# A change to a kernel

A Trainium2 kernel in raw Bass. Each change is traced through the code before it is run; then its result is given, and at the end why.

## The inputs

From the reference program:

~~~python
kernel_name = 'mk_audio_tower_d1_tok_audfeat768_r4_e4d5e6'
~~~

The reference program's inputs, by name, type and shape:

~~~text
x: float32 [128, 256, 192]
L0_tok_W_w: float32 [192, 192]
L0_tok_W_b: float32 [192]
L0_tok_b: float32 [192]
L0_tok_V_w: float32 [1, 192]
L0_tok_V_b: float32 [1]
L0_tok_P_w: float32 [192, 192]
L0_tok_P_b: float32 [192]
L0_attn_w_qkv: float32 [576, 192]
L0_attn_w_proj: float32 [192, 192]
L0_attn_b_proj: float32 [192]
L0_ffn_router_w: float32 [192, 4]
L0_ffn_router_b: float32 [4]
L0_ffn_w1: float32 [4, 192, 192]
L0_ffn_b1: float32 [4, 192]
L0_ffn_w2: float32 [4, 192, 192]
L0_ffn_b2: float32 [4, 192]
~~~

## The kernel

This version passes the check below. Parts that the changes do not touch are left out, as marked.

~~~python
import numpy as np
import concourse.bass as bass
from concourse import mybir
from contextlib import ExitStack
F32 = mybir.dt.float32
F16 = mybir.dt.float16
BF16 = mybir.dt.bfloat16
ALU = mybir.AluOpType
ACT = mybir.ActivationFunctionType
AX = mybir.AxisListType
C = 192
CA, CB = 128, 64
NT = 128
NP = 127
S = 256
HEADS, GRP, QUAD = 8, 2, 4
G8 = C // HEADS // 3
SCALE = float(C // HEADS) ** -0.5
# ... lines 19 to 24 left out
def seen(count):
    return max(count, 0) if isinstance(count, int) else count
def within(x, n):
    return not isinstance(x, int) or 0 <= x < n
# ... lines 29 to 38 left out
def setup(nc, t, dram):
    with ExitStack() as ctx:
        sb = lambda name, shape, dt: ctx.enter_context(nc.sbuf_tensor(name, shape, dt))
        sem = lambda name: ctx.enter_context(nc.semaphore(name))
# ... lines 43 to 52 left out
        loads += [(b2f[:, :], dram["b2"]),
# ... lines 54 to 56 left out
                  (t.brouter[:, :], dram["brouter"]), (t.b1[:, :], dram["b1"]),
# ... lines 58 to 90 left out
        def _(dve):
# ... lines 92 to 99 left out
            for name, _, a, b in splits:
                for src, k in ((a, 0), (b, 2)):
                    hi, lo = t.split[name][k], t.split[name][k + 1]
                    nc.vector.tensor_tensor(lo[:, :], src[:, :], hi[:, :], ALU.subtract)
            nc.vector.tensor_tensor(t.b2_lo[:, :], b2f[:, :], t.b2_hi[:, :], ALU.subtract)
def tokenize(nc, t, dram, NB):
    NG = NB // G
    with ExitStack() as ctx:
        sb = lambda name, shape, dt=F32: ctx.enter_context(nc.sbuf_tensor(name, shape, dt))
        ps = lambda name, shape, dt=F32: ctx.enter_context(nc.psum_tensor(name, shape, dt))
        sem = lambda name: ctx.enter_context(nc.semaphore(name))
# ... lines 111 to 114 left out
        score = sb("score", [128, 2, G, 4])
# ... lines 116 to 152 left out
        def _(sp):
            xt_d, xn_d = dram["xt"], dram["xn"]
            def load_xt(g, par):
                if within(g, NG):
                    sp.wait_ge(pe_a, seen(g * G - 4))
                    for dst, lo, hi in ((xt_a[:, par], 0, CA), (xt_b[0:CB, par], CA, C)):
                        src = xt_d[bass.ds(g, 1), :, lo:hi, :].rearrange("g b c s -> c (g b) s")
# ... lines 160 to 172 left out
        def _(pe):
            pe.wait_ge(ones, 3)
            def body(i, par, half):
                for k in range(G):
# ... lines 177 to 186 left out
                    if k == 0 and within(i - 1, NG):
                        pe.wait_ge(dve_score, seen(i * G))
                        nc.tensor.matmul(p_down[:, 0:2 * G], t.below[:, :], score[:, 1 - par, :, 0:2],
# ... lines 190 to 195 left out
                    if within(u, NB):
# ... lines 197 to 200 left out
                        for odd in range(2):
                            nc.tensor.matmul(pt[two][:, 0:128], xn[:, par, k, odd * C:odd * C + CA], band[:, two, odd, :],
                                             start=(odd == 0), stop=(odd == 1), skip_group_check=True)
                        for odd in range(2):
                            last = nc.tensor.matmul(pt[two][0:CB, 128:256], xn[:, par, k, odd * C + CA:(odd + 1) * C], band[:, two, odd, :],
                                                    start=(odd == 0), stop=(odd == 1), skip_group_check=True)
# ... lines 207 to 216 left out
        def _(act):
            def body(i, par, half):
                for k in range(G):
# ... lines 220 to 224 left out
                    if k == 1 and within(i - 1, NG):
                        act.wait_ge(dve_shifted, seen(i))
                        nc.scalar.activation(expo[:, :, :], shifted[:, :, :], ACT.Exp).then_inc(act_exp, 1)
# ... lines 228 to 239 left out
        def _(dve):
# ... lines 241 to 243 left out
            def softmax(i, par, step):
# ... lines 245 to 247 left out
                if step == 0:
                    dve.wait_ge(pe_down, seen(i))
                    nc.vector.tensor_copy(score[:, par, :, 2:4], p_down[:, 0:2 * G].rearrange("p (b l) -> p b l", l=2))\
                        .then_inc(dve_right, 1)
                    dve.wait_ge(dve_right, seen(i))
                    nc.vector.tensor_reduce(least[:, :], score[:, par, :, :], AX.X, ALU.max, negate=True).then_inc(dve_least, 1)
                    dve.wait_ge(dve_least, seen(i))
                    nc.vector.tensor_tensor(shifted[:, :, :], score[:, par, :, :],
                                            least[:, :].unsqueeze(2).broadcast_to([128, G, 4]), ALU.add).then_inc(dve_shifted, 1)
                elif step == 1:
                    dve.wait_ge(act_exp, seen(i))
                    nc.vector.tensor_reduce(total[:, :], expo[:, :, :], AX.X, ALU.add).then_inc(dve_total, 1)
# ... lines 260 to 268 left out
            def body(i, par, half):
                for k in range(G):
                    n, two = i * G + k, k % 2
                    if within(n, NB):
                        dve.wait_ge(act_tanh, seen(n + 1))
                        for odd in range(2):
                            last = nc.vector.tensor_tensor_reduce(out=tanhs[:, two, odd * C:(odd + 1) * C], in0=tanhs[:, two, odd * C:(odd + 1) * C],
                                                                  in1=t.vw[:, :], scale=1.0, scalar=t.vb[:, 0:1], op0=ALU.mult,
                                                                  op1=ALU.add, accum_out=score[:, par, k, odd:odd + 1])
# ... lines 278 to 287 left out
                            last = nc.vector.scalar_tensor_tensor(out=band[:, 1 - two, odd, :], in0=t.below[:, :],
                                                                  scalar=weight_up[:, up, kk, odd:odd + 1],
                                                                  in1=diag[:, 1 - two, odd, :], op0=ALU.mult, op1=ALU.add)
                        last.then_inc(dve_band, 1)
                    u = n - 2 * G - 1
                    if within(u, NB):
                        dve.wait_ge(act_h, seen(u + 1))
                        nc.vector.bn_stats(t.stats[:, bass.ds(u * 6, 6)], t.h[:, bass.ds(u * C, C)]).then_inc(dve_stats, 1)
            loop(dve, body)
        @block.gpsimd
        def _(pool):
            def body(i, par, half):
                for k in range(G):
                    n, two = i * G + k, k % 2
                    u = n - 2 * G + 1
                    if within(u, NB):
                        up, kk = (par, k + 1) if k < G - 1 else (1 - par, 0)
                        if k == G - 1:
                            pool.wait_ge(dve_weight, seen(i))
                        pool.wait_ge(dve_band, seen(u - 1))
                        nc.gpsimd.tensor_tensor(diag[:, 1 - two, :, :], t.ident[:, :].unsqueeze(1).broadcast_to([128, 2, 128]),
                                                weight[:, up, kk, 0:2].unsqueeze(2).broadcast_to([128, 2, 128]), ALU.mult)\
                            .then_inc(pool_diag, 1)
            loop(pool, body)
def norm_terms(nc, t, NB, name):
    with ExitStack() as ctx:
        sb = lambda n, shape: ctx.enter_context(nc.sbuf_tensor(name + n, shape, F32))
        step, var_made, root_made = (ctx.enter_context(nc.semaphore(name + n)) for n in ("step", "var_made", "root_made"))
        mean, gap, sq, var = (sb(x, [128, NB]) for x in ("mean", "gap", "sq", "var"))
        st = t.stats[:, 0:6 * NB].rearrange("p (b s) -> p b s", s=6)
        block = ctx.enter_context(nc.Block())
        @block.vector
        def _(dve):
            nc.vector.tensor_tensor(mean[:, :], st[:, :, 1], st[:, :, 4], ALU.add)
            nc.vector.tensor_tensor(gap[:, :], st[:, :, 1], st[:, :, 4], ALU.subtract)
            nc.vector.tensor_tensor(var[:, :], st[:, :, 2], st[:, :, 5], ALU.add).then_inc(step, 1)
            dve.wait_ge(step, 1)
            nc.vector.tensor_tensor(sq[:, :], gap[:, :], gap[:, :], ALU.mult)
            nc.vector.tensor_scalar(var[:, :], var[:, :], 1.0 / C, EPS, ALU.mult, ALU.add).then_inc(step, 1)
            dve.wait_ge(step, 2)
            nc.vector.scalar_tensor_tensor(out=var[:, :], in0=sq[:, :], scalar=0.25, in1=var[:, :],
                                           op0=ALU.mult, op1=ALU.add).then_inc(var_made, 1)
            dve.wait_ge(root_made, 1)
            nc.vector.scalar_tensor_tensor(out=t.shift[:, 0:NB], in0=mean[:, :], scalar=-0.5, in1=t.rstd[:, 0:NB],
                                           op0=ALU.mult, op1=ALU.mult)
        @block.gpsimd
        def _(pool):
            pool.wait_ge(var_made, 1)
            nc.gpsimd.tensor_tensor(t.rstd[:, 0:NB], var[:, :], t.half[:, 0:NB], ALU.pow).then_inc(root_made, 1)
def attend(nc, t, NB):
    with ExitStack() as ctx:
        sb = lambda name, shape, dt=F32: ctx.enter_context(nc.sbuf_tensor(name, shape, dt))
        ps = lambda name, shape, dt=F32: ctx.enter_context(nc.psum_tensor(name, shape, dt))
        sem = lambda name: ctx.enter_context(nc.semaphore(name))
        M = 3
        hn = sb("hn", [128, 256])
        x_hi = sb("x_hi", [128, 2, 128], F16)
        x_lo = sb("x_lo", [128, 128], F16)
        qn = sb("qn", [128, M, 3, HEADS, 32], F16)
        kn = sb("kn", [128, M, 3, HEADS, 32], F16)
        vn = sb("vn", [128, M, 3, HEADS, 32])
        kt = sb("kt", [128, M, GRP, 3, 128], F16)
        qt = sb("qt", [128, M, GRP, 2, 128], F16)
        qm = sb("qm", [128, M, GRP, 3, 128], F16)
        top4 = sb("top4", [128, M, HEADS, 4])
        top1 = sb("top1", [128, M, HEADS])
        probs = sb("probs", [128, HEADS, 768])
        ot = sb("ot", [128, 3, 128])
        inv = sb("att_inv", [128, GRP, 3, QUAD])
        att = sb("att", [128, 256])
        y_hi = sb("y_hi", [128, 2, 128], F16)
        y_lo = sb("y_lo", [128, 128], F16)
        p_max = [ps("p_max0", [128, 4, 128]), ps("p_max1", [128, 4, 128])]
        p_max5 = ps("p_max5", [128, 4, 128])
        p_s = [ps("p_s0", [128, 4, 128]), ps("p_s1", [128, 4, 128])]
        p_s5 = ps("p_s5", [128, 4, 128])
        p_o = ps("p_o", [128, 4, 128])
        p_x = ps("p_x", [128, 512])
        p_x16 = p_x[:, :].bitcast(F16)
        consts = sem("consts")
# ... lines 368 to 381 stand in the diff
        dve_inv = [sem(f"dve_inv{g}") for g in range(GRP)]
        dve_att = [sem(f"dve_att{g}") for g in range(GRP)]
        pe_att, act_y, dve_y = sem("pe_attt"), sem("act_y"), sem("dve_y")
        pe_proj, pool_bias, dve_h = sem("pe_proj"), sem("pool_bias"), sem("dve_h")
        dve_dup = sem("dve_dup")
        dve_st = sem("dve_st")
        block = ctx.enter_context(nc.Block())
        def loop(eng, body):
            for i in range(-3, 2):
                body(i, i % M)
            triples = (NB - 5) // M
            with eng.Fori(0, triples) as j:
                for r in range(M):
                    body(j * M + (2 + r), (2 + r) % M)
            for i in range(2 + M * triples, NB + 1):
                body(i, i % M)
        @block.tensor
        def _(pe):
            pe.wait_ge(consts, 3)
            wqkv, wproj = t.split["wqkv"], t.split["wproj"]
            last_reader = ((dve_lo, 2), (dve_qm[1], 0), (dve_qkn, 2), (act_kt, 2), (dve_qt, 2), (dve_qm[0], 1), (dve_y, -1), (dve_h, -1))
            def bank_read(i, s):
                while not isinstance(i, int) or i >= -3:
                    i, s = (i, s - 1) if s else (i - 1, HEADS - 1)
                    reader, d = last_reader[s]
                    if within(i + d, NB):
                        return reader, i + d + 1
                return consts, 0
            def shared(i, m, s):
                if s == 0 and within(i + 2, NB):
                    pe.wait_ge(act_ln, seen(i + 3))
                    pe.wait_ge(*bank_read(i, s))
                    nc.tensor.transpose(p_x[:, 0:128], hn[:, 0:128], t.ident[:, :])
                    nc.tensor.transpose(p_x[:, 128:256], hn[:, 128:256], t.ident[:, :]).then_inc(pe_hnt, 1)
                if s == 1 and within(i, NB):
                    pe.wait_ge(*bank_read(i, s))
                    q_with_max(i, m, 1)
                if s == 2 and within(i + 2, NB):
                    pe.wait_ge(dve_lo, seen(i + 3))
                    pe.wait_ge(*bank_read(i, s))
                    matmul_split(nc, p_x[:, :], (x_hi[:, 0, :], x_lo[:, :], x_hi[:, 1, :]),
                                 [w[:, :] for w in wqkv]).then_inc(pe_qkv, 1)
                if s == 3 and within(i + 2, NB):
                    pe.wait_ge(*bank_read(i, s))
                    b = (m + 2) % M
                    for g in range(GRP):
                        for kind in range(3):
                            o = g * 3 + kind
                            last = nc.tensor.transpose(p_x16[:, o * 128:(o + 1) * 128],
                                                       kn[:, b, kind, QUAD * g:QUAD * (g + 1), :].rearrange("p h d -> p (h d)"),
                                                       t.ident16[:, :])
                    last.then_inc(pe_kt, 1)
                if s == 4 and within(i + 2, NB):
                    pe.wait_ge(*bank_read(i, s))
                    b = (m + 2) % M
                    for g in range(GRP):
                        for kind in range(2):
                            o = g * 2 + kind
                            last = nc.tensor.transpose(p_x16[:, o * 128:(o + 1) * 128],
                                                       qn[:, b, kind, QUAD * g:QUAD * (g + 1), :].rearrange("p h d -> p (h d)"),
                                                       t.ident16[:, :])
                    last.then_inc(pe_qt, 1)
                if s == 5 and within(i + 1, NB):
                    pe.wait_ge(*bank_read(i, s))
                    q_with_max(i + 1, (m + 1) % M, 0)
                if s == 6 and within(i - 1, NB):
                    pe.wait_ge(*bank_read(i, s))
                    pe.wait_ge(dve_dup, seen(i))
                    nc.tensor.transpose(p_x[:, 0:128], att[:, 0:128], t.ident[:, :])
                    nc.tensor.transpose(p_x[:, 128:256], att[:, 128:256], t.ident[:, :]).then_inc(pe_att, 1)
                if s == 7 and within(i - 1, NB):
                    pe.wait_ge(*bank_read(i, s))
                    matmul_split(nc, p_x[:, 0:C], (y_hi[:, 0, :], y_lo[:, :], y_hi[:, 1, :]),
                                 [w[:, :] for w in wproj]).then_inc(pe_proj, 1)
            def q_with_max(b, m, g):
                pe.wait_ge(dve_m[g], seen(b + 1))
                for kind in range(3):
                    last = nc.tensor.transpose(p_x16[:, kind * 128:(kind + 1) * 128],
# ... lines 460 to 512 stand in the diff
                    blocks = (slice(0, 2), slice(0, 3, 2), slice(1, 3))[kind]
                    for j in range(QUAD):
                        h = QUAD * g + j
                        last = nc.tensor.matmul(p_o[32 * j:32 * j + 32, blocks, :], vn[0:NP, m, kind, h, :],
                                                probs[0:NP, h, kind * 256:(kind + 1) * 256].rearrange("p (x q) -> p x q", x=2),
                                                start=(kind == 0), stop=(kind == 2), skip_group_check=True)
                if half == 1:
                    last.then_inc(pe_o[g], 1)
            def outputs_back(b, g):
                pe.wait_ge(act_o[g], seen(b + 1))
                for x in range(3):
                    last = nc.tensor.transpose(p_o[:, x, :], ot[:, x, :], t.ident[:, :])
                last.then_inc(pe_on[g], 1)
# ... lines 526 to 532 stand in the diff
                        outputs_back(i - 1, 1)
                    if 4 <= s < 6 and within(i, NB):
                        outputs(i, m, 0, s - 4)
                    if s == 6 and within(i, NB):
                        outputs_back(i, 0)
            loop(pe, body)
        @block.scalar
        def _(act):
            def body(i, m):
                b2 = (m + 2) % M
                for s in range(HEADS):
                    if s == 0 and within(i + 2, NB):
                        act.wait_ge(pe_hnt, seen(i + 3))
                        act.wait_ge(pe_qkv, seen(i + 2))
                        nc.scalar.activation(x_hi[:, :, :], p_x[:, 0:256].rearrange("p (a n) -> p a n", a=2), ACT.Copy)\
                            .then_inc(act_hi, 1)
                    if s == 2 and within(i - 1, NB):
                        outputs_out(i - 1, 1)
                    if s == 2 and within(i + 2, NB):
                        act.wait_ge(pe_qkv, seen(i + 3))
                        nc.scalar.activation(qn[:, b2, 0:2, :, 0:G8],
                                             p_x[:, 0:128].rearrange("p (a h d) -> p a h d", a=2, d=G8), ACT.Copy)
                        nc.scalar.activation(kn[:, b2, :, :, 0:G8],
                                             p_x[:, 128:320].rearrange("p (a h d) -> p a h d", a=3, d=G8), ACT.Copy)\
                            .then_inc(act_high, 1)
                        nc.scalar.activation(vn[:, b2, :, :, 0:G8],
                                             p_x[:, 320:512].rearrange("p (a h d) -> p a h d", a=3, d=G8), ACT.Copy)\
                            .then_inc(act_v, 1)
                    if s == 3 and within(i + 2, NB):
                        act.wait_ge(pe_kt, seen(i + 3))
                        nc.scalar.activation(kt[:, b2, :, :, :].rearrange("p g k n -> p (g k n)"), p_x16[:, 0:768], ACT.Copy)\
                            .then_inc(act_kt, 1)
                    if s == 6 and within(i, NB):
                        outputs_out(i, 0)
                    if s == 6 and within(i - 1, NB):
# ... lines 568 to 575 stand in the diff
                        for o, lo, hi in ((0, 0, C), (C, CA, C)):
# ... lines 577 to 592 stand in the diff
                nc.scalar.activation(ot[:, :, :], p_o[:, 0:3, :], ACT.Copy).then_inc(act_o[g], 1)
            loop(act, body)
        @block.vector
        def _(dve):
            nc.vector.memset(qn[:, :, :, :, :].rearrange("p m k h d -> p (m k h d)"), 0.0).then_inc(dve_st, 1)
            nc.vector.memset(kn[:, :, :, :, :].rearrange("p m k h d -> p (m k h d)"), 0.0).then_inc(dve_st, 1)
            nc.vector.memset(vn[:, :, :, :, :].rearrange("p m k h d -> p (m k h d)"), 0.0).then_inc(dve_st, 1)
            dve.wait_ge(dve_st, 3)
            for m in range(M):
                nc.vector.memset(kn[:, m, :, :, 24:25], 1.0)
                last = nc.vector.memset(vn[:, m, :, :, G8:G8 + 1], 1.0)
            last.then_inc(consts, 3)
            def body(i, m):
                b2, b1 = (m + 2) % M, (m + 1) % M
                for s in range(HEADS):
                    if s == 0 and within(i + 2, NB):
                        dve.wait_ge(act_hi, seen(i + 3))
                        nc.vector.tensor_tensor(x_lo[:, :], p_x[:, 0:128], x_hi[:, 0, :], ALU.subtract)
                        nc.vector.tensor_tensor(x_hi[CB:128, 1, :], p_x[CB:128, 128:256], x_hi[CB:128, 1, :], ALU.subtract)\
                            .then_inc(dve_lo, 1)
                    if s == 1 and within(i, NB):
                        max_out(i, m, 1)
                    if s == 2 and within(i + 2, NB):
                        dve.wait_ge(act_v, seen(i + 3))
                        nc.vector.tensor_tensor(qn[:, b2, 0:2, :, 8:16].rearrange("p a h d -> p (a h) d"),
                                                p_x[:, 0:128].rearrange("p (a d) -> p a d", d=G8),
                                                qn[:, b2, 0:2, :, 0:8].rearrange("p a h d -> p (a h) d"), ALU.subtract)
                        nc.vector.tensor_tensor(kn[:, b2, :, :, 16:24].rearrange("p a h d -> p (a h) d"),
                                                p_x[:, 128:320].rearrange("p (a d) -> p a d", d=G8),
                                                kn[:, b2, :, :, 0:8].rearrange("p a h d -> p (a h) d"), ALU.subtract)
                        nc.vector.tensor_copy(kn[:, b2, :, :, 8:16], kn[:, b2, :, :, 0:8])
                        nc.vector.tensor_copy(qn[:, b2, 0:2, :, 16:24], qn[:, b2, 0:2, :, 0:8]).then_inc(dve_low, 1)
                        dve.wait_ge(dve_low, seen(i + 3))
                        nc.vector.tensor_copy(qn[:, b2, 2, :, 0:24], qn[:, b2, 1, :, 0:24]).then_inc(dve_qkn, 1)
                    if s == 3 and within(i - 1, NB):
                        normalize(i - 1, 1)
                    if s == 4 and within(i + 2, NB):
                        dve.wait_ge(pe_qt, seen(i + 3))
                        nc.vector.tensor_copy(qt[:, b2, :, :, :].rearrange("p g k n -> p (g k n)"), p_x16[:, 0:512]).then_inc(dve_qt, 1)
                    if s == 5 and within(i + 1, NB):
                        max_out(i + 1, b1, 0)
                    if s == 6 and within(i - 1, NB):
                        dve.wait_ge(act_y, seen(i))
                        nc.vector.tensor_tensor(y_lo[:, :], p_x[:, 0:128], y_hi[:, 0, :], ALU.subtract)
                        nc.vector.tensor_tensor(y_hi[CB:128, 1, :], p_x[CB:128, 128:256], y_hi[CB:128, 1, :], ALU.subtract)\
                            .then_inc(dve_y, 1)
                    if s == 7 and within(i, NB):
                        normalize(i, 0)
                    if s == 7 and within(i - 1, NB):
                        b = i - 1
                        dve.wait_ge(pe_proj, seen(i))
# ... lines 644 to 664 stand in the diff
                        last = nc.vector.tensor_tensor(qn[:, m, x, hs, 24], a, c, ALU.min)
                    last.then_inc(dve_m[g], 1)
            def max_out(b, m, g):
                dve.wait_ge(pe_qm[g], seen(b + 1))
                nc.vector.tensor_copy(qm[:, m, g, :, :].rearrange("p k n -> p (k n)"), p_x16[:, 0:384]).then_inc(dve_qm[g], 1)
            def normalize(b, g):
                dve.wait_ge(pe_on[g], seen(b + 1))
                on = p_o[:, 0:3, :].rearrange("p x (h d) -> p x h d", d=32)
                nc.vector.reciprocal(inv[:, g, :, :], on[:, :, :, G8]).then_inc(dve_inv[g], 1)
                dve.wait_ge(dve_inv[g], seen(b + 1))
                if g == 0:
                    dve.wait_ge(pe_att, seen(b))
                nc.vector.tensor_tensor(att[:, 0:C].rearrange("p (x h d) -> p x h d", x=3, d=G8)[:, :, QUAD * g:QUAD * (g + 1), :],
                                        on[:, :, :, 0:G8],
                                        inv[:, g, :, :].unsqueeze(3).broadcast_to([128, 3, QUAD, G8]), ALU.mult)\
                    .then_inc(dve_att[g], 1)
                if g == 1:
                    dve.wait_ge(dve_att[1], seen(b + 1))
                    nc.vector.tensor_copy(att[:, C:256], att[:, CA:C]).then_inc(dve_dup, 1)
            loop(dve, body)
        @block.gpsimd
        def _(pool):
            def body(i, m):
                if within(i + 3, NB):
                    b = i + 3
                    pool.wait_ge(act_ln, seen(i + 4))
                    nc.gpsimd.tensor_tensor(t.h[:, bass.ds(b * C, C)], t.h[:, bass.ds(b * C, C)], t.bproj[:, :], ALU.add)\
                        .then_inc(pool_bias, 1)
            loop(pool, body)
def feed_forward(nc, t, dram, NB):
    NG = NB // G
    NW = G * NT
    with ExitStack() as ctx:
        sb = lambda name, shape, dt=F32: ctx.enter_context(nc.sbuf_tensor(name, shape, dt))
        ps = lambda name, shape, dt=F32: ctx.enter_context(nc.psum_tensor(name, shape, dt))
        sem = lambda name: ctx.enter_context(nc.semaphore(name))
        hn = sb("f_hn", [128, 2, 256])
        res = sb("f_res", [128, 2, G, C])
        x_hi = sb("f_hi", [128, 2, 2, G, 128], F16)
        x_lo = sb("f_lo", [128, 2, G, 128], F16)
        logit = sb("logit", [128, G, NE])
        top = sb("top", [128, G])
        ranked = sb("ranked", [128, G, NE])
        best = sb("best", [128, G])
        pick = sb("pick", [128, G, 2, NE], F16)
        pick_t = sb("pick_t", [2 * NE, 2, G, 128], F16)
        gel = sb("gel", [128, HCH, NW])
        out_sb = sb("out_sb", [128, 2, G, C])
        p_t = [ps(f"f_t{i}", [128, 2, 128]) for i in range(2)]
        p_log = ps("f_log", [128, G, NE])
        p_pick = ps("f_pick", [128, 1024], F16)
        p_w = [ps(f"f_w{i}", [128, 512]) for i in range(2)]
        p_y = [ps(f"f_y{i}", [128, 512]) for i in range(2)]
        act_ln, pe_t, act_hi, dve_lo = sem("f_act_ln"), sem("f_pe_t"), sem("f_act_hi"), sem("f_dve_lo")
        pe_log, pool_res = sem("f_pe_log"), sem("f_pool_res")
        steps = [sem(f"f_pick{k}") for k in range(7)]
        dve_pick, pe_pick, dve_pt = sem("f_dve_pick"), sem("f_pe_pick"), sem("f_dve_pt")
        pe_w = [sem(f"f_pe_w{c}") for c in range(HCH)]
        act_g = [sem(f"f_act_g{c}") for c in range(HCH)]
        pe_y, dve_y = sem("f_pe_y"), sem("f_dve_y")
        stored = [sem("stored_even"), sem("stored_odd")]
        block = ctx.enter_context(nc.Block())
        def loop(eng, body):
            for i in range(-1, 3):
                body(i, i % 2, i // 2)
            pairs = (NG - 1 - 3) // 2
            with eng.Fori(0, pairs) as j:
                body(j * 2 + 3, 1, j + 1)
                body(j * 2 + 4, 0, j + 2)
            for i in range(3 + 2 * pairs, NG):
                body(i, i % 2, i // 2)
        @block.tensor
        def _(pe):
            w1, wr = t.split["w1"], t.split["wrouter"]
            def rows_t(i, par, k):
                g, n = i + 1, (i + 1) * G + k
                if not within(g, NG):
                    return
                pe.wait_ge(act_ln, seen(n + 1))
                pe.wait_ge(dve_lo, seen(n - 1))
# ... lines 745 to 804 left out
        def _(act):
            def norm(i, k):
                n = (i + 1) * G + k
                if within(i + 1, NG):
                    act.wait_ge(pe_t, seen(n - 1))
                    act.wait_ge(pool_res, seen(n - 1))
                    for o, lo, hi in ((0, 0, C), (C, CA, C)):
                        last = nc.scalar.activation(hn[:, k % 2, o:o + hi - lo], t.h[:, bass.ds(n * C + lo, hi - lo)], ACT.Identity,
                                                    scale=t.rstd[:, bass.ds(n, 1)], bias=t.shift[:, bass.ds(n, 1)])
# ... lines 814 to 821 left out
            def body(i, par, half):
                for c in range(HCH):
                    if c < G:
                        norm(i, c)
                    if within(i, NG):
                        act.wait_ge(pe_w[c], seen(i + 1))
                        act.wait_ge(pe_y, seen(i * G))
                        nc.scalar.activation(gel[:, c, :], p_w[c % 2][:, :], ACT.Gelu, bias=t.b1[:, c:c + 1]).then_inc(act_g[c], 1)
# ... lines 830 to 833 left out
        def _(dve):
# ... lines 835 to 841 left out
            def choose(i):
# ... lines 843 to 848 left out
                nc.vector.tensor_reduce(top[:, :], logit[:, :, :], AX.X, ALU.max).then_inc(steps[1], 1)
# ... lines 850 to 855 left out
                nc.vector.tensor_reduce(best[:, :], ranked[:, :, :], AX.X, ALU.max).then_inc(steps[4], 1)
# ... lines 857 to 894 left out
        def _(sp):
            def body(i, par, half):
                if within(i, NG):
                    sp.wait_ge(dve_y, seen(i * G + G))
                    dst = dram["out"][bass.ds(i, 1), :, :, :].rearrange("g b p d -> p (g b) d")
                    sp.dma_start(dst, out_sb[0:NP, par, :, :]).then_inc(stored[par], 16)
# ... lines 901 to 903 left out
def audio_tower(nc, dram, NB):
    t = Tensors()
    with ExitStack() as ctx:
# ... lines 907 to 920 left out
        t.b1 = sb("b1", [128, HCH])
# ... lines 922 to 932 left out
def kernel(x, L0_tok_W_w, L0_tok_W_b, L0_tok_b, L0_tok_V_w, L0_tok_V_b, L0_tok_P_w, L0_tok_P_b,
# ... lines 934 to 938 left out
    NB = x.shape[0]
# ... lines 940 to 946 left out
    w = np.asarray(L0_attn_w_qkv).reshape(3, HEADS, 3, G8, C).transpose(4, 0, 2, 1, 3).reshape(C, 3 * C)
# ... lines 948 to 953 left out
    arr["b1"] = np.asarray(L0_ffn_b1).reshape(HCH, 128).T
# ... lines 955 to 959 left out
    dram = {n: nc.dram_tensor("in_" + n, a.shape, mybir.dt.from_np(a.dtype), kind="ExternalInput").ap() for n, a in arr.items()}
    dram["out"] = nc.dram_tensor("out", (NB // G, G, NP, C), F32, kind="ExternalOutput").ap()
    audio_tower(nc, dram, NB)
    r = run_bass_kernel_spmd(nc, [{"in_" + n: a for n, a in arr.items()}], core_ids=[0])
    return r.results[0]["out"].reshape(NB, NP, C)
~~~

## The check

Each version is built for the chip and then run in the instruction-level simulator with its race detector on. The run must end, and the outputs must be finite and agree with the reference within bounds. A version can fail by a data race, a semaphore race, a deadlock, NaN or inf, wrong values, a read of memory that it has not written, or a refusal by the build. The simulator fills memory that was never written with NaN and refuses most reads of bytes that still belong to an earlier tile. The race detector takes semaphore waits and drains, with what follows from them, as order. Queue order serves between TensorE's matmuls and transposes, except in the row-tile case below; on another engine it does not order a compute instruction's write after an earlier compute instruction's read, whatever the distance. It also counts as data races, when nothing orders them, two engines on one PSUM bank and 32-partition quadrant, reads included; two matmuls from different row tiles of one tiling mode into one bank and quadrant; and two Pool instructions in which different Q7 cores both read or both write the same 16 partitions, the cores being counted from each operand's start partition. A wait on an engine's compute instruction covers its earlier compute instructions. Most reads of SBUF or PSUM bytes last written under another tensor's name are refused, padding included.

## Change 1, to the kernel above

~~~diff
--- before.py
+++ after.py
@@ -368,14 +368,11 @@
         act_ln, pe_hnt, act_hi, dve_lo = sem("act_ln"), sem("pe_hnt"), sem("act_hi"), sem("dve_lo")
         pe_qkv, act_high, act_v, dve_low, dve_qkn = sem("pe_qkv"), sem("act_high"), sem("act_v"), sem("dve_low"), sem("dve_qkn")
         pe_kt, act_kt, pe_qt, dve_qt = sem("pe_kt"), sem("act_kt"), sem("pe_qt"), sem("dve_qt")
-        pe_max = [sem(f"pe_max{h}") for h in range(HEADS)]
-        dve_max = [sem(f"dve_max{h}") for h in range(HEADS)]
-        dve_max5 = [sem(f"dve_max5{g}") for g in range(GRP)]
+        pe_max, dve_max0, dve_max1, dve_max5 = sem("pe_max"), sem("dve_max0"), sem("dve_max1"), sem("dve_max5")
         dve_m = [sem(f"dve_m{g}") for g in range(GRP)]
         pe_qm = [sem(f"pe_qm{g}") for g in range(GRP)]
         dve_qm = [sem(f"dve_qm{g}") for g in range(GRP)]
-        pe_s = [sem(f"pe_s{h}") for h in range(HEADS)]
-        act_e = [sem(f"act_e{h}") for h in range(HEADS)]
+        pe_s, act_e0, act_e1, act_e5 = sem("pe_s"), sem("act_e0"), sem("act_e1"), sem("act_e5")
         pe_o = [sem(f"pe_o{g}") for g in range(GRP)]
         act_o = [sem(f"act_o{g}") for g in range(GRP)]
         pe_on = [sem(f"pe_on{g}") for g in range(GRP)]
@@ -460,53 +457,53 @@
                                                qn[:, m, kind, QUAD * g:QUAD * (g + 1), :].rearrange("p h d -> p (h d)"),
                                                t.ident16[:, :])
                 last.then_inc(pe_qm[g], 1)
-            def products(i, m, s):
+            def products(i, m, u):
                 b, b1, m1 = i, i + 1, (m + 1) % M
-                has_s, has_m = within(b, NB), within(b1, NB)
-                g = s // QUAD
-                if has_s:
-                    r = slice(32 * (s % QUAD), 32 * (s % QUAD) + 32)
-                    k, q = kt[r, m, g], qm[r, m, g]
+                g, lo = u // 2, 2 * (u % 2)
+                strip = lambda j, n: slice(32 * j, 32 * j + n)
+                s_a = s_b = m_c = m_d = None
+                if within(b, NB):
+                    s_a, s_b = ((kt[strip(j, 32), m, g], qm[strip(j, 32), m, g]) for j in (lo, lo + 1))
+                if within(b1, NB):
+                    m_c, m_d = ((kt[strip(j, 24), m1, g], qt[strip(j, 24), m1, g]) for j in (2 - lo, 3 - lo))
+                def score(o, x, kind, cols):
+                    k, q = x
+                    return nc.tensor.matmul(o, k[:, kind, :], q[:, cols, :], start=True, stop=True, skip_group_check=True)
+                def maximum(o, x, kind, cols):
+                    k, q = x
+                    return nc.tensor.matmul(o, q[:, kind, :], k[:, cols, :], start=True, stop=True, skip_group_check=True)
+                if s_a:
                     pe.wait_ge(dve_qm[g], seen(b + 1))
-                    if s >= 2:
-                        pe.wait_ge(act_e[s - 2], seen(b + 1))
-                    else:
-                        pe.wait_ge(act_e[s + 6], seen(b))
-                    nc.tensor.matmul(p_s[s % 2][:, 0:2, :], k[:, 0, :], q[:, 0:2, :], start=True, stop=True, skip_group_check=True)
-                if has_m:
-                    hd = s ^ 2
-                    r1 = slice(32 * (hd % QUAD), 32 * (hd % QUAD) + 24)
-                    k1, q1 = kt[r1, m1, g], qt[r1, m1, g]
+                    pe.wait_ge(act_e5, seen(4 * b + u))
+                    score(p_s5[:, 0:2, :], s_a, 2, slice(1, 3))
+                    pe.wait_ge(act_e1, seen(4 * b + u))
+                    score(p_s[1][:, 0:2, :], s_b, 0, slice(0, 2))
+                if m_c:
                     pe.wait_ge(dve_qt, seen(b1 + 1))
                     pe.wait_ge(act_kt, seen(b1 + 1))
-                    if s >= 2:
-                        pe.wait_ge(dve_max[s - 2], seen(b1 + 1))
-                    else:
-                        pe.wait_ge(dve_max[s + 6], seen(b1))
-                    nc.tensor.matmul(p_max[s % 2][:, 0:2, :], q1[:, 0, :], k1[:, 0:2, :], start=True, stop=True, skip_group_check=True)
-                if has_s:
-                    nc.tensor.matmul(p_s[s % 2][:, 2:4, :], k[:, 1, :], q[:, 0:3:2, :], start=True, stop=True, skip_group_check=True)
-                if has_m:
-                    nc.tensor.matmul(p_max[s % 2][:, 2:4, :], q1[:, 1, :], k1[:, 0:2, :], start=True, stop=True, skip_group_check=True)
-                if has_s:
-                    if s % 2 == 0:
-                        pe.wait_ge(act_e[s - 1] if s else act_e[7], seen(b + 1 if s else b))
-                    else:
-                        pe.wait_ge(pe_s[s - 1], seen(b + 1))
-                    o = 2 * (s % 2)
-                    nc.tensor.matmul(p_s5[:, o:o + 2, :], k[:, 2, :], q[:, 1:3, :], start=True, stop=True, skip_group_check=True)\
-                        .then_inc(pe_s[s], 1)
-                if has_m:
-                    if s % QUAD == 0:
-                        pe.wait_ge(dve_max5[1 - g], seen(b1 + g))
-                    else:
-                        pe.wait_ge(pe_max[s - 1], seen(b1 + 1))
-                    nc.tensor.matmul(p_max5[:, hd % QUAD, :], q1[:, 1, :], k1[:, 2, :], start=True, stop=True, skip_group_check=True)\
-                        .then_inc(pe_max[s], 1)
+                    if u % 2 == 0:
+                        pe.wait_ge(dve_max5, seen(2 * b1 + g))
+                    maximum(p_max5[:, 2 - lo, :], m_c, 1, slice(2, 3))
+                    pe.wait_ge(dve_max1, seen(4 * b1 + u))
+                    maximum(p_max[1][:, 0:2, :], m_d, 0, slice(0, 2))
+                if s_a:
+                    pe.wait_ge(act_e0, seen(4 * b + u))
+                    score(p_s[0][:, 0:2, :], s_a, 0, slice(0, 2))
+                    score(p_s[1][:, 2:4, :], s_b, 1, slice(0, 3, 2))
+                if m_c:
+                    pe.wait_ge(dve_max0, seen(4 * b1 + u))
+                    maximum(p_max[0][:, 0:2, :], m_c, 0, slice(0, 2))
+                    maximum(p_max[1][:, 2:4, :], m_d, 1, slice(0, 2))
+                if s_a:
+                    score(p_s[0][:, 2:4, :], s_a, 1, slice(0, 3, 2))
+                    score(p_s5[:, 2:4, :], s_b, 2, slice(1, 3)).then_inc(pe_s, 1)
+                if m_c:
+                    maximum(p_max[0][:, 2:4, :], m_c, 1, slice(0, 2))
+                    maximum(p_max5[:, 3 - lo, :], m_d, 1, slice(2, 3)).then_inc(pe_max, 1)
             def outputs(b, m, g, half):
                 kinds = ((0, 1), (2,))[half]
                 if half == 0:
-                    pe.wait_ge(act_e[QUAD * g + 3], seen(b + 1))
+                    pe.wait_ge(act_e0, seen(4 * b + 2 * g + 2))
                     pe.wait_ge(act_v, seen(b + 1))
                     pe.wait_ge(dve_att[1 - g], seen(b + g))
                 for kind in kinds:
@@ -526,7 +523,8 @@
             def body(i, m):
                 for s in range(HEADS):
                     shared(i, m, s)
-                    products(i, m, s)
+                    if s % 2 == 0:
+                        products(i, m, s // 2)
                     if s < 2 and within(i - 1, NB):
                         outputs(i - 1, (m - 1) % M, 1, s)
                     if s == 2 and within(i - 1, NB):
@@ -568,8 +566,8 @@
                         act.wait_ge(pe_att, seen(i))
                         nc.scalar.activation(y_hi[:, :, :], p_x[:, 0:256].rearrange("p (a n) -> p a n", a=2), ACT.Copy)\
                             .then_inc(act_y, 1)
-                    if within(i, NB):
-                        exponentials(i, s)
+                    if within(i, NB) and s % 2 == 0:
+                        exponentials(i, s // 2)
                     if s == 7 and within(i + 3, NB):
                         b = i + 3
                         act.wait_ge(pe_hnt, seen(i + 3))
@@ -577,16 +575,16 @@
                             last = nc.scalar.activation(hn[:, o:o + hi - lo], t.h[:, bass.ds(b * C + lo, hi - lo)], ACT.Identity,
                                                         scale=t.rstd[:, bass.ds(b, 1)], bias=t.shift[:, bass.ds(b, 1)])
                         last.then_inc(act_ln, 1)
-            def exponentials(b, h):
-                act.wait_ge(pe_s[h], seen(b + 1))
-                act.wait_ge(pe_o[h // QUAD], seen(b))
-                one = nc.scalar.activation(probs[:, h, 0:512], p_s[h % 2][:, :, :].rearrange("p x n -> p (x n)"), ACT.Exp, scale=SCALE)
-                if h % 2 == 0:
-                    one.then_inc(act_e[h], 1)
-                else:
-                    nc.scalar.activation(probs[:, h - 1:h + 1, 512:768],
-                                         p_s5[:, :, :].rearrange("p (h x) n -> p h (x n)", h=2), ACT.Exp, scale=SCALE)\
-                        .then_inc(act_e[h], 1)
+            def exponentials(b, u):
+                h = 2 * u
+                act.wait_ge(pe_s, seen(4 * b + u + 1))
+                act.wait_ge(pe_o[u // 2], seen(b))
+                nc.scalar.activation(probs[:, h:h + 2, 512:768],
+                                     p_s5[:, :, :].rearrange("p (h x) n -> p h (x n)", h=2), ACT.Exp, scale=SCALE).then_inc(act_e5, 1)
+                nc.scalar.activation(probs[:, h + 1, 0:512], p_s[1][:, :, :].rearrange("p x n -> p (x n)"), ACT.Exp, scale=SCALE)\
+                    .then_inc(act_e1, 1)
+                nc.scalar.activation(probs[:, h, 0:512], p_s[0][:, :, :].rearrange("p x n -> p (x n)"), ACT.Exp, scale=SCALE)\
+                    .then_inc(act_e0, 1)
             def outputs_out(b, g):
                 act.wait_ge(pe_o[g], seen(b + 1))
                 act.wait_ge(pe_on[1 - g], seen(b + g))
@@ -644,21 +642,22 @@
                         dve.wait_ge(pool_bias, seen(i))
                         nc.vector.tensor_tensor(t.h[:, bass.ds(b * C, C)], p_x[:, 0:C], t.h[:, bass.ds(b * C, C)], ALU.add)\
                             .then_inc(dve_h, 1)
-                    if within(i + 1, NB):
-                        row_maxima(i + 1, b1, s)
+                    if within(i + 1, NB) and s % 2 == 0:
+                        row_maxima(i + 1, b1, s // 2)
                     if s == 7 and within(i - 1, NB):
                         b = i - 1
                         dve.wait_ge(dve_h, seen(i))
                         nc.vector.bn_stats(t.stats[:, bass.ds(b * 6, 6)], t.h[:, bass.ds(b * C, C)])
-            def row_maxima(b, m, h):
-                g = h // QUAD
-                dve.wait_ge(pe_max[h], seen(b + 1))
-                nc.vector.tensor_reduce(top4[:, m, h ^ 2, :], p_max[h % 2][:, :, 0:NP], AX.X, ALU.max, negate=True).then_inc(dve_max[h], 1)
-                if h % QUAD == QUAD - 1:
+            def row_maxima(b, m, u):
+                g, c = u // 2, (2 * u) ^ 2
+                dve.wait_ge(pe_max, seen(4 * b + u + 1))
+                nc.vector.tensor_reduce(top4[:, m, c + 1, :], p_max[1][:, :, 0:NP], AX.X, ALU.max, negate=True).then_inc(dve_max1, 1)
+                nc.vector.tensor_reduce(top4[:, m, c, :], p_max[0][:, :, 0:NP], AX.X, ALU.max, negate=True).then_inc(dve_max0, 1)
+                if u % 2 == 1:
                     hs = slice(QUAD * g, QUAD * (g + 1))
-                    nc.vector.tensor_reduce(top1[:, m, hs], p_max5[:, :, 0:NP], AX.X, ALU.max, negate=True).then_inc(dve_max5[g], 1)
-                    dve.wait_ge(dve_max[h], seen(b + 1))
-                    dve.wait_ge(dve_max5[g], seen(b + 1))
+                    nc.vector.tensor_reduce(top1[:, m, hs], p_max5[:, :, 0:NP], AX.X, ALU.max, negate=True).then_inc(dve_max5, 1)
+                    dve.wait_ge(dve_max0, seen(4 * b + u + 1))
+                    dve.wait_ge(dve_max5, seen(2 * b + g + 1))
                     for x, a, c in ((0, top4[:, m, hs, 0], top4[:, m, hs, 1]),
                                     (1, top4[:, m, hs, 2], top1[:, m, hs]),
                                     (2, top4[:, m, hs, 3], top1[:, m, hs])):
~~~

### Trace

1. The diff, in order.
 - Semaphores: the lists `pe_max`, `dve_max`, `dve_max5`, `pe_s`, `act_e` become eight single counters.
 - `products`: one call per two heads (`u` = 0..3). It touches banks p_s[0], p_s[1], p_s5, p_max[0], p_max[1], p_max5 from row strips lo, lo+1, 2-lo, 3-lo.
 - `outputs`: waits on `act_e0` at 4b+2g+2.
 - PE, ACT and DVE bodies call the helpers only at even s.
 - `exponentials`: p_s5, then p_s[1], then p_s[0].
 - `row_maxima`: p_max[1], p_max[0], and p_max5 at odd u.

2. Head indices. For u=0, lo=0: scores use strips 0,1 and maxima strips 2,3. DVE has c = 0^2 = 2, so p_max[0] goes to top4 head 2 and p_max[1] to head 3. For u=1, lo=2: maxima use strips 0,1 and c=0. For u=2, g=1 and c = 4^2 = 6. In p_max5 the columns are 2-lo and 3-lo: 2,3 and then 0,1, each equal to its strip. ACT reads p_s5 as (h x): columns 0:2 are head h, from s_a, and 2:4 are h+1, from s_b. The products kind 0, 1, 2 keep the column pairs 0:2, 0:3:2 and 1:3. The values agree.

3. Counter values. `pe_s` rises once per unit, so block b, unit u ends at 4b+u+1, which ACT awaits. PE waits for 4b+u on act_e5/e1/e0, meaning all earlier units. At b=0,u=0 this is 0; at b=5,u=2 it is 22, the count after unit 1. `dve_max5` rises at u=1 and u=3: for u=0 PE asks 2*b1, for u=2 it asks 2*b1+1. Both are exact. Each counter has one incrementing engine and no clear, and two consecutive increments are separated by a handshake. No semaphore race appears.

4. Could the new pairing deadlock? At s=0 PE issues unit 0; ACT and DVE consume it at their s=0. At s=2 PE needs act_e*≥4b+1 and dve_max*≥4b1+1, which those supply. `outputs_back(i - 1, 1)` follows unit 1 and needs act_o[1], which ACT makes at the start of its s=2 from `outputs` issued at PE s=0,1. At s=4 `outputs(i, m, 0, 0)` needs act_e0≥4b+2, given at ACT s=2, and dve_att[1]≥b, given at DVE s=3. At s=6 ACT runs outputs_out(i, 0) before unit 3, needing pe_o[0] from PE s=5. DVE's dve_m[1] comes at s=6 and PE needs it at the next s=1. On the last block the `m_c` part vanishes and row_maxima is skipped likewise. No cycle.

5. SBUF hazards. In row_maxima at u=1, `dve.wait_ge(dve_max0, 4b+2)` covers the p_max[1] reduction before it, and unit 0. `dve_max5` covers top1. A rewrite of top4[m] comes three blocks later, after a pe_max whose PE chain passed `pe.wait_ge(dve_m[g], ...)`, so it follows the old min reads. For probs, ACT waits pe_o[u//2]≥b, the previous readers. `outputs` waits on the last ACT increment of unit 2g+1, so all three activations are covered.

6. PSUM between engines. p_s5, p_s[1] and p_s[0] are each first written after act_e5, act_e1, act_e0 respectively. p_max[1] and p_max[0] follow dve_max1 and dve_max0. p_max5 at odd u has no DVE wait, but DVE reads that bank only after odd units, and the even unit's wait covers the preceding read. The engine-to-engine side closes.

7. PSUM between TensorE row tiles. Strip j is partitions 32j, so heads lo and lo+1 are different row tiles of the 32-row mode. The output spans all 128 partitions. p_s[0] is written by s_a twice and p_s[1] by s_b twice: one row tile each. For p_s5, take u=0: `score(p_s5[:, 0:2, :], s_a, 2, ...)` from row tile 0, and at the end `score(p_s5[:, 2:4, :], s_b, 2, ...)` from row tile 1. Both touch one bank and all four quadrants. Is there an order between them?

8. The waits lying between them are act_e1≥4b, dve_qt, act_kt, dve_max5, dve_max1, act_e0 and dve_max0, all at values of earlier units or blocks. None follows from this unit's first matmul, since `pe_s` is incremented only on the second p_s5 write itself and `pe_max` after it. The old body had `pe.wait_ge(pe_s[s - 1], ...)` exactly between the two p_s5 writes, and that line is gone. Disjoint columns do not help, as the unit of conflict is bank and quadrant.

9. Does the spacing help? Two later s_a matmuls on tile 0 stand between, into p_s[0]. If a matmul on tile 0 starts only after the previous one on tile 0 ends, and matmuls start in program order, the first p_s5 write would be finished. The Trainium skill (TensorE: Matmul & The Clock Gate) does say matmuls start and end in program order, but also that different row tiles run concurrently. Its PSUM page says different row tiles may not access one bank at the same time and software must synchronise them. The check grants queue order except across row tiles, so the literal reading leaves the pair unordered; a detector chaining starts within a tile would accept it.

10. The same for p_max5: `maximum(p_max5[:, 2 - lo, :], m_c, ...)` from tile 2 and `maximum(p_max5[:, 3 - lo, :], m_d, ...)` from tile 3 in u=0, with no semaphore covering the first. It already occurs at i=-1, where s_a is None. From unit 0 to unit 1 the old `pe_max[s - 1]` wait is gone too, though full-row work from `shared` at s=2 lies between them there.

11. Weighing. Indices, counters, SBUF order and reader handshakes hold. The exposed place is the removed same-engine wait between row tiles: p_max5 at i=-1 first, then p_s5 from i=0, on every schedule. The only relief is the round-robin spacing of step 9, which the stated rule does not grant. The forecast is a data race on a PSUM bank, with some room for a pass if the detector credits that spacing.

Verdict before the run: it fails with a data race (chance of passing: 40 in 100).

### Result

The version failed with a data race.

~~~text
PsumBankConflict: PSUM bank conflict (core 0): PE WRITE(p_max5) and the earlier PE WRITE(p_max5) both use PSUM bank 2, partitions 0-31, and nothing orders them: the earlier instruction is PE instruction #1364 and engine PE is only synchronized with PE instructions through #1361. PSUM collision: two Tensor Engine matmuls from different row tiles (stationary operands at SBUF partitions 64 and 96, tiling mode 32x128) write the same PSUM bank quadrant (partitions 0-127 and 0-127) without ordering. The PE array runs different row tiles of one tiling mode concurrently; on trn2 this is NRT error 1004 (PSUM_COLLISION) at 4 or more fp32 columns per matmul and silently wrong sums at 1-2 columns.
Prior Instruction I-1682 :  PE Matmult wait:S[dve_max5]>=0 out=[dt.float32@p_max5_set+256:[[512, 128], [1, 128]]] in=[dt.float16@kt_set+147712:[[2304, 24], [1, 128]], dt.float16@qt_set+98432:[[1536, 24], [1, 128]]] start_tensor_calc=True stop_tensor_calc=True tile_size=(32, 128) tile_position=(64, 0) 
Current Instruction I-1689 :  PE Matmult out=[dt.float32@p_max5_set+384:[[512, 128], [1, 128]]] in=[dt.float16@kt_set+221440:[[2304, 24], [1, 128]], dt.float16@qt_set+147584:[[1536, 24], [1, 128]]] start_tensor_calc=True stop_tensor_calc=True tile_size=(32, 128) tile_position=(96, 0)  update:S[pe_max]++1
~~~

## Trying a fix

Steps 8 and 10 of the trace found this. PE #1364 is `maximum(p_max5[:, 2 - lo, :], ...)`, row tile 64, at i=-1, u=0; the current write is `maximum(p_max5[:, 3 - lo, :], ...)`, tile 96. PE is synchronized only through #1361. Both p_s5 writes and p_max5 from unit 0 to 1 share the slip.

~~~diff
--- before.py
+++ after.py
@@ -374,4 +374,5 @@
         dve_qm = [sem(f"dve_qm{g}") for g in range(GRP)]
         pe_s, act_e0, act_e1, act_e5 = sem("pe_s"), sem("act_e0"), sem("act_e1"), sem("act_e5")
+        pe_s5, pe_max5 = sem("pe_s5"), sem("pe_max5")
         pe_o = [sem(f"pe_o{g}") for g in range(GRP)]
         act_o = [sem(f"act_o{g}") for g in range(GRP)]
@@ -476,5 +477,5 @@
                     pe.wait_ge(dve_qm[g], seen(b + 1))
                     pe.wait_ge(act_e5, seen(4 * b + u))
-                    score(p_s5[:, 0:2, :], s_a, 2, slice(1, 3))
+                    score(p_s5[:, 0:2, :], s_a, 2, slice(1, 3)).then_inc(pe_s5, 1)
                     pe.wait_ge(act_e1, seen(4 * b + u))
                     score(p_s[1][:, 0:2, :], s_b, 0, slice(0, 2))
@@ -484,6 +485,6 @@
                     if u % 2 == 0:
                         pe.wait_ge(dve_max5, seen(2 * b1 + g))
-                    maximum(p_max5[:, 2 - lo, :], m_c, 1, slice(2, 3))
                     pe.wait_ge(dve_max1, seen(4 * b1 + u))
+                    maximum(p_max5[:, 2 - lo, :], m_c, 1, slice(2, 3)).then_inc(pe_max5, 1)
                     maximum(p_max[1][:, 0:2, :], m_d, 0, slice(0, 2))
                 if s_a:
@@ -497,7 +498,9 @@
                 if s_a:
                     score(p_s[0][:, 2:4, :], s_a, 1, slice(0, 3, 2))
+                    pe.wait_ge(pe_s5, seen(4 * b + u + 1))
                     score(p_s5[:, 2:4, :], s_b, 2, slice(1, 3)).then_inc(pe_s, 1)
                 if m_c:
                     maximum(p_max[0][:, 2:4, :], m_c, 1, slice(0, 2))
+                    pe.wait_ge(pe_max5, seen(4 * b1 + u + 1))
                     maximum(p_max5[:, 3 - lo, :], m_d, 1, slice(2, 3)).then_inc(pe_max, 1)
             def outputs(b, m, g, half):
~~~

Each first write to p_s5 or p_max5 now signals, and the second waits for that count, which rises once per unit. The moved dve_max1 wait follows pe_max of the preceding unit and so orders p_max5 between units. All awaited increments are already issued or independent, so no cycle arises, and two semaphores are fewer than the change removed. The risk left is a fault that the early stop at i=-1 hid. Chance of passing: 88 in 100.

The patched version passed the check.

The run confirms that the added waits satisfy the detector; it was not run on a chip. The patch cures the fault. The second write now waits for the first, and at odd `u` the first `p_max5` write also waits for the DVE read of `p_max[1]`. "p_max5 from unit 0 to 1" is too broad: in most blocks the `dve_qm[1]` wait at s=2 already covers it. The list also leaves out the step from unit 2 to unit 3, which no wait of the changed version covers at `i` = -1 and `i` = 0; the moved `dve_max1` wait orders it too. No run tested the `p_s5` or unit-to-unit hunks alone.

## Why change 1 failed

The rule that decides is in the check and on the PSUM page of the Trainium skill: matmuls from different row tiles of one tiling mode must not write one bank and quadrant unordered. Before the change, `pe.wait_ge(pe_max[s - 1], seen(b1 + 1))` stood before each `p_max5` write except the first of each group of four, which waited on `dve_max5`.

Chip harm is unclear. Truly overlapping writes of this width collide, but four matmuls stand between this pair, two of them on the first write's own row tile. Whether that spacing prevents overlap was not run.

The trace in hindsight. Steps 7, 8 and 10 decided it; step 10 placed the first occurrence correctly.
Step 8 is false in "all at values of earlier units or blocks": `dve_qt` and `act_kt` wait for `seen(b1 + 1)`, block b1's own count. They still cover no matmul of this unit.
Step 10's "full-row work from `shared` at s=2 lies between them there" fails at `i` = NB-2, where `within(i + 2, NB)` is false; the only full-row work between there comes from s=0 and s=1, such as the transposes of `q_with_max`.
The result settles step 9's doubt: the detector does not credit two intervening matmuls on the same tile.
The failing run did not reach the `p_s5` pair or the step from unit 0 to unit 1. The patched version orders both, the latter by the moved `pe.wait_ge(dve_max1, seen(4 * b1 + u))`.

To carry over. When matmuls from different row strips are interleaved and per-instruction semaphores are merged into one counter per unit, list each pair of row tiles of one tiling mode that writes one PSUM bank and quadrant, and find a wait covering the first write. Further matmuls on the same two row tiles in between did not satisfy the checker.
